# A change to a kernel

A Trainium2 kernel in raw Bass. Each change is traced through the code before it is run; then its result is given, and at the end why.

## The kernel

This version passes the check below. Parts that the changes do not touch are left out, as marked.

~~~python
import math
from collections import namedtuple
from contextlib import ExitStack, contextmanager
import concourse.bass as bass
from concourse import mybir
ACT = mybir.ActivationFunctionType
ALU = mybir.AluOpType
AXX = mybir.AxisListType.X
F32 = mybir.dt.float32
U8 = mybir.dt.uint8
B_ALL = 32
P = 128
NB = 8
GB = 4
NG = NB // GB
GT = GB * P
L = 77
# ... lines 18 to 21 left out
def sublayer(nc, names):
    with ExitStack() as ctx:
        sems = {}
        nums = []
        for n in names.split():
            h = ctx.enter_context(nc.semaphore(f"{n}_{nc.next_id()}"))
            sems[n] = h
            nums.append(h.num)
        yield namedtuple("Semaphores", sems)(**sems), ctx
        nums.sort()
        first = prev = nums[0]
        for v in nums[1:] + [None]:
            if v is None or v != prev + 1:
                nc.gpsimd.sem_clear(range(first, prev + 1))
                first = v
            prev = v
        nc.all_engine_barrier()
def bc(ap, shape):
    return ap.broadcast_to(shape)
def pe_transpose4(nc, tiles, bank, ident):
    for j, t in enumerate(tiles):
        ins = nc.tensor.transpose(bank[:, j * P:(j + 1) * P], t, ident)
    return ins
def dve_ln_stats(nc, dve, E, s, k, src):
    st, mv = E.ln_stats[k % 2], E.ln_mv[k % 2]
    for b in range(GB):
        ins = nc.vector.bn_stats(st[:, b, :], src[:, b, :])
    ins.then_inc(s.ln_stats, 1)
    dve.wait_ge(s.ln_stats, k + 1)
    for b in range(GB):
        ins = nc.vector.bn_aggr(mv[:, b, :], st[:, b, :])
    ins.then_inc(s.ln_var, 1)
def dve_ln_apply(nc, dve, E, s, k, src, dst, scale=None, shift=None):
    mv, rstd = E.ln_mv[k % 2], E.ln_rstd[k % 2]
    dve.wait_ge(s.ln_std, k + 1)
    nc.vector.reciprocal(rstd[:], E.ln_std[k % 2][:]).then_inc(s.ln_rstd, 1)
    dve.wait_ge(s.ln_rstd, k + 1)
    for b in range(GB):
        ins = nc.vector.tensor_scalar(dst[:, b, :], src[:, b, :], mv[:, b, 0:1], rstd[:, b:b + 1],
                                      ALU.subtract, ALU.mult)
    if scale is not None:
        ins.then_inc(s.ln_core, 1)
        dve.wait_ge(s.ln_core, 2 * k + 1)
        ins = nc.vector.tensor_tensor(dst, dst, bc(scale.unsqueeze(1), [P, GB, P]), ALU.mult)
        ins.then_inc(s.ln_core, 1)
        dve.wait_ge(s.ln_core, 2 * k + 2)
        ins = nc.vector.tensor_tensor(dst, dst, bc(shift.unsqueeze(1), [P, GB, P]), ALU.add)
    return ins
def dve_layernorm(nc, dve, E, s, k, src, dst, scale=None, shift=None):
    dve_ln_stats(nc, dve, E, s, k, src)
    return dve_ln_apply(nc, dve, E, s, k, src, dst, scale, shift)
def act_table(nc, E, func):
    nc.scalar.activation(E.act_warm[:], E.eps5[:], func)
def act_layernorm(nc, act, E, s, k):
# ... lines 76 to 81 stand in the diff
def alloc_common(nc, ctx, E):
    def t(n, s, d=F32):
        return ctx.enter_context(nc.sbuf_tensor(n, s, d))
    E.x = t("x_res", [P, NB, P]); E.r = t("r_res", [P, NB, P]); E.xt = t("x_T", [P, NB * P]); E.ctxT = t("ctx_T", [DC, NB, L])
    E.vmask8 = t("vmask8", [P, NB, L], U8); E.tmask8 = t("tmask8", [P, NB], U8)
    E.act_warm = t("act_warm", [P, 1])
    E.ln_stats = [t(f"ln_stats{i}", [P, GB, 6]) for i in range(2)]
    E.ln_mv = [t(f"ln_mv{i}", [P, GB, 2]) for i in range(2)]
    E.ln_std = [t(f"ln_std{i}", [P, GB]) for i in range(2)]
    E.ln_rstd = [t(f"ln_rstd{i}", [P, GB]) for i in range(2)]
    E.ps = ctx.enter_context(nc.psum_tensor("banks", [P, 8, 512], F32))
# ... lines 93 to 102 stand in the diff
    PB = 2
# ... lines 104 to 371 stand in the diff
    NJ = H * D // P
    CG = GB * L
    proj = [("k", g, j) for g in range(NG) for j in range(NJ)] + [("q", g, j) for g in range(NG) for j in range(NJ)] + \
           [("v", t, 0) for t in range(NB)]
    NU = len(proj)
    with sublayer(nc, "xt_ps xt u_ps ua ud vz pz rb s_ps mx sub ex sm rz nm pt_ps pt zt_ps zt o_ps res w_ld" + LN) as (s, ctx):
        sb = E.scratch(ctx)
        QT = sb("QT", [P, NJ, NB * P]); KT = sb("KT", [P, NJ, NB, 2, L]); VA = sb("VA", [P, NB, H * D])
        MX = sb("MX", [P, 2, H]); SM = sb("SM", [P, 3, H, L]); SU = sb("SU", [P, 2, H]); RZ = sb("RZ", [P, 2, H])
        PT = sb("PT", [P, 2, H, P]); ZT = sb("ZT", [P, 2, NJ * P])
        XB = E.r
        on_act = [u for u in range(NU) if u % 2 == 0]
        on_dve = [u for u in range(NU) if u % 2 == 1]
        def unit_out(u):
# ... lines 386 to 392 left out
        def done(eng, u):
            if u % 2 == 0:
                eng.wait_ge(s.ua, u // 2 + 1)
            else:
                eng.wait_ge(s.ud, u // 2 + 1)
        with nc.Block() as block:
            @block.sync
            def _(sp):
                for dst, src in prefetch:
                    sp.dma_start(dst, src).then_inc(s.w_ld, 16)
# ... lines 403 to 405 left out
            def _(pe):
                for g in range(NG):
                    pe_transpose4(nc, [E.x[:, g * GB + b, :] for b in range(GB)], PS[:, 4 + g, :], E.ident).then_inc(s.xt_ps, 1)
                for u, (kind, a, j) in enumerate(proj):
                    if u >= 4:
                        done(pe, u - 4)
                    if kind == "k":
                        nc.tensor.matmul(PS[:, u % 4, 0:CG], W.wk[:, j * P:(j + 1) * P],
                                         E.ctxT[:, a * GB:(a + 1) * GB, :].rearrange("c b l -> c (b l)"), start=True, stop=True).then_inc(s.u_ps, 1)
                    elif kind == "v":
                        nc.tensor.matmul(PS[0:L, u % 4, :], E.ctxT[:, a, :], W.wv, start=True, stop=True).then_inc(s.u_ps, 1)
                    else:
                        pe.wait_ge(s.xt, a + 1)
                        nc.tensor.matmul(PS[:, u % 4, :], W.wq[:, j * P:(j + 1) * P], E.xt[:, a * GT:(a + 1) * GT],
                                         start=True, stop=True).then_inc(s.u_ps, 1)
                for u in range(NU - 4, NU):
                    done(pe, u)
                def scores(t):
                    if t >= 2:
                        pe.wait_ge(s.sub, t - 1)
# ... lines 426 to 428 left out
                    ins.then_inc(s.s_ps, 1)
                def transposes(t):
                    pe.wait_ge(s.nm, t + 1)
                    for a in range(2):
                        k = 2 * t + a
                        if k >= 2:
                            pe.wait_ge(s.pt, k - 1)
                        for h in range(4):
                            ins = nc.tensor.transpose(PS[0:L, 4 + a, h * P:(h + 1) * P], SM[:, t % 3, 4 * a + h, :], E.ident)
                        ins.then_inc(s.pt_ps, 1)
                def mix(t):
                    if t >= 1:
                        pe.wait_ge(s.zt, t)
                    for a in range(2):
                        pe.wait_ge(s.pt, 2 * t + a + 1)
                        for h in range(4 * a, 4 * a + 4):
                            ins = nc.tensor.matmul(PS[h % 2 * D:(h % 2 + 1) * D, 6, h // 2 * P:(h // 2 + 1) * P], VA[:, t, h * D:(h + 1) * D],
                                                   PT[:, t % 2, h, :], start=True, stop=True)
                    ins.then_inc(s.zt_ps, 1)
                def project(t):
                    pe.wait_ge(s.zt, t + 1)
                    if t >= 1:
                        pe.wait_ge(s.res, t)
                    for j in range(NJ):
                        ins = nc.tensor.matmul(PS[:, 7, 0:P], ZT[:, t % 2, j * P:(j + 1) * P], W.wo[:, j, :], start=j == 0, stop=j == NJ - 1)
                    ins.then_inc(s.o_ps, 1)
# ... lines 455 to 464 left out
            def _(act):
                act_table(nc, E, ACT.Exp)
                for g in range(NG):
                    act.wait_ge(s.xt_ps, g + 1)
                    nc.scalar.copy(E.xt[:, g * GT:(g + 1) * GT], PS[:, 4 + g, :]).then_inc(s.xt, 1)
                for u in on_act:
                    act.wait_ge(s.u_ps, u + 1)
                    if proj[u][0] == "v":
                        act.wait_ge(s.vz, 1)
# ... lines 474 to 505 left out
            def _(dve):
# ... lines 507 to 515 left out
                for i in range(NB + 3):
                    if i < NB:
                        sc = PS[:, 2 * (i % 2):2 * (i % 2) + 2, 0:4 * L].rearrange("p a (h l) -> p a h l", l=L)
# ... lines 519 to 547 left out
def moe(nc, E, kind, coming=(), store=None):
    W, PS = E.w, E.ps
# ... lines 550 to 565 left out
    with sublayer(nc, "rm_stats rm_var rm_m2 rm_ms rm_std rm_rstd tn xt_ps xt cn cn_ps cn_row lg_ps lg m8 m8m rep sel sub ex "
                      "selx den rden wt wt_ps wtT_ps wtT b2_ps acc0 accb b1 "
                      "xo c_ld st h_ps act_done dve_h glu sig gs gl2 lin hid y_ps acc res" + LN) as (s, ctx):
        sb = E.scratch(ctx)
        TN = sb("TN", [P, NB, P]) if rms else None
# ... lines 571 to 576 left out
        T1 = sb("T1", [P, 2, GT]); T2 = sb("T2", [P, 2, GT]); T3 = sb("T3", [P, 2, GT])
        R = sb("R", [P, NB, P])
        CN = sb("CN", [P, NE]); CNR = sb("CNR", [P, NE]); HALF = sb("HALF", [P, P]) if kind == "gated" else None
        b1p = sb("b1p", [P, NE, 2]) if kind == "swiglu" else None
        src = TN if rms else E.x
        with nc.Block() as block:
# ... lines 583 to 681 left out
            def _(act):
# ... lines 683 to 689 left out
                for u, (e, g) in enumerate(units):
# ... lines 691 to 698 left out
                    if kind == "gelu":
                        for j in range(4):
                            act.wait_ge(s.h_ps, first[u] + j + 1)
                            ins = nc.scalar.activation(HT[:, u % 2, j, :], PS[:, (first[u] + j) % 4, :], ACT.Gelu,
                                                       bias=W.b1[:, e, j:j + 1]).then_inc(s.act_done, 1)
# ... lines 704 to 740 left out
            def _(dve):
                if rms:
                    for g in range(NG):
                        st, mv = E.ln_stats[g], E.ln_mv[g]
# ... lines 745 to 901 left out
def l1_attn(nc, E):
    W, PS = E.w, E.ps
    H, D = 16, 8
    with sublayer(nc, "xt_ps xt qk_ps v_ps neg pos ex q v kv_ps kvm ks kvd n_ps den rz zn zt_ps zt o_ps rb res" + LN) as (s, ctx):
        sb = E.scratch(ctx)
        NEGP = sb("NEG", [P, 2 * NG, GT]); Q = sb("Q", [P, 2 * NG, GT])
        V = sb("V", [P, NB, P + 1])
        KVD = sb("KVD", [P, 2, P + H]); KS = sb("KS", [P, NB]); DEN = sb("DEN", [P, 2, H]); RZ = sb("RZ", [P, 2, H])
        ZN = sb("ZN", [P, 2, P]); ZT = sb("ZT", [P, 2, P]); R = E.r
# ... lines 911 to 940 left out
                def project(t):
                    pe.wait_ge(s.zn, t + 1)
                    if t >= 2:
                        pe.wait_ge(s.res, t - 1)
                    else:
                        pe.wait_ge(s.q, 2 * NG)
                    nc.tensor.transpose(PS[:, 4 + t % 2, 0:P], ZN[:, t % 2, :], E.ident).then_inc(s.zt_ps, 1)
                    pe.wait_ge(s.zt, t + 1)
                    o = PS[:, 4 + t % 2, P:2 * P]
                    nc.tensor.matmul(o, ZT[:, t % 2, :], W.wo, start=True, stop=True).then_inc(s.o_ps, 1)
# ... lines 951 to 999 left out
                def normalise(t):
                    dve.wait_ge(s.n_ps, t + 1)
                    n = PS[:, 2 + t % 2, :]
                    nc.vector.tensor_scalar(DEN[:, t % 2, :], n[:, P:P + H], 1e-6, None, ALU.add).then_inc(s.den, 1)
                    dve.wait_ge(s.den, t + 1)
                    nc.vector.reciprocal(RZ[:, t % 2, :], DEN[:, t % 2, :]).then_inc(s.rz, 1)
                    dve.wait_ge(s.rz, t + 1)
                    if t >= 2:
                        dve.wait_ge(s.zt_ps, t - 1)
                    nc.vector.tensor_tensor(ZN[:, t % 2, :].rearrange("p (h d) -> p h d", d=D), n[:, 0:P].rearrange("p (h d) -> p h d", d=D),
                                            bc(RZ[:, t % 2, :].unsqueeze(2), [P, H, D]), ALU.mult).then_inc(s.zn, 1)
# ... lines 1011 to 1028 left out
def xattn16(nc, E):
    W, PS = E.w, E.ps
    H, D = 16, 8
    CG = GB * L
    S = P + D
    with sublayer(nc, "xt_ps xt q_ps q k_ps k v_ps v vz vb pz kd rb s_ps mx sub ex sm rz nm pt_ps pt zt_ps zt o_ps res" + LN) as (s, ctx):
        sb = E.scratch(ctx)
        QT = sb("QT", [P, NG, GT]); KT = sb("KT", [P, NB, L]); VA = sb("VA", [L, NB, P]); VB = sb("VB", [P, 2, H * S])
        KD = sb("KD", [P, 2, H, L]); MX = sb("MX", [P, 2, H]); SM = sb("SM", [P, 3, H, L])
        PT = sb("PT", [P, 2, H, P]); SU = sb("SU", [P, 2, H]); RZ = sb("RZ", [P, 2, H]); ZT = sb("ZT", [P, 2, P])
# ... lines 1039 to 1096 left out
                def project(t):
                    pe.wait_ge(s.zt, t + 1)
                    nc.tensor.matmul(PS[:, 6 + t % 2, P:2 * P], ZT[:, t % 2, :], W.wo, start=True, stop=True).then_inc(s.o_ps, 1)
# ... lines 1100 to 1207 left out
def gla(nc, E):
    W, PS = E.w, E.ps
    H, D, C = 16, 64, 64
    HD = H * D
    NJ = HD // P
# ... lines 1213 to 1220 left out
    with sublayer(nc, "xt_ps xt xn zero pair gb u eg lg la lm sq qc kc ssq ssm lss rn qn kn v0 v1 exs kqd rt dece dec qt kt qdt at s1 oe ot res" + LN) as (s, ctx):
        sb = E.scratch(ctx)
        XN = sb("XN", [P, NB, P])
# ... lines 1224 to 1421 left out
                        nc.vector.tensor_copy((QN if n == "Q" else KN)[:, p], pr).then_inc(s.qc if n == "Q" else s.kc, 1)
# ... lines 1423 to 1461 left out
def ffn(nc, E, post_norm=False):
    W, PS = E.w, E.ps
    NH = 4
    with sublayer(nc, "xn xt_ps xt h_ps hid y_ps xr res po pr" + LN) as (s, ctx):
        sb = E.scratch(ctx)
        XN = sb("XN", [P, NB, P]); HT = sb("HT", [P, NG, NH, GT]); R = sb("R", [P, NB, P])
# ... lines 1468 to 1527 left out
def l2_xattn_in(nc, E, prefetch=(), stores=None, coming=()):
    W, PS = E.w, E.ps
    H, D, TOP = 4, 32, 32
    CG = GB * L
    NRD = TOP // 8
    with sublayer(nc, "xt_ps xt q_ps q k_ps k v_ps v xn tm mb s_ps sc m8 wk sub ex ne nx exn den rden wh aw att at_ps at c_ps ct f_ps f x1 x2 mk bf w_ld st_x c_ld st" + LN) as (s, ctx):
        sb = E.scratch(ctx)
        U = sb("U", [P, NB, P]); FO = sb("FO", [P, NB, 2 * P])
        vmask = sb("vmask", [P, NB, L]); tmask = sb("tmask", [P, NB])
        QT = sb("QT", [P, NG, GT]); KT = sb("KT", [P, NB, L]); V = sb("V", [L, NB, P]); XN = sb("XN", [P, NB, P])
        MB = sb("MB", [P, NB, L]); TM = sb("TM", [P, NB])
        SC = sb("SC", [P, NG, H, GB, L]); WK = sb("WK", [P, H, GB, L]); M8 = sb("M8", [P, NG, NRD, H, GB, 8])
# ... lines 1540 to 1542 left out
        with nc.Block() as block:
# ... lines 1544 to 1630 left out
            def _(dve):
# ... lines 1632 to 1664 left out
                for g in range(NG):
# ... lines 1666 to 1668 left out
                    for r in range(NRD):
                        src = SC[:, g] if r == 0 else WK[:]
# ... lines 1671 to 1697 left out
def s4d_kernel(nc, E, k_dram, prefetch=()):
    W = E.w
    N = 64
# ... lines 1701 to 1703 left out
        sb = E.scratch(ctx)
# ... lines 1705 to 1707 left out
        NR_ = sb("NR", [P, N]); NI = sb("NI", [P, N]); T = [sb(f"T{i}", [P, N]) for i in range(8)]
# ... lines 1709 to 1822 left out
def s4d_conv(nc, E, k_dram, u_dram, y_dram, prefetch):
    PS = E.ps
    DCH = 16
    NCH = P // DCH
    with sublayer(nc, "u_ld t_ld0 t_ld1 ur_ps ur y_ps y y_st w_ld") as (s, ctx):
        sb = E.scratch(ctx)
        U = sb("U", [P, B_ALL, P]); Y = sb("Y", [P, B_ALL, P]); T = sb("T", [P, 2, DCH, P]); UR = sb("UR", [P, B_ALL, P])
        t_ld = [s.t_ld0, s.t_ld1]
        with nc.Block() as block:
            @block.sync
            def _(sp):
                sp.dma_start(U[:], u_dram).then_inc(s.u_ld, 16)
                for c in range(NCH):
                    if c >= 2:
                        sp.wait_ge(s.y_ps, c - 1)
                    src = k_dram[c * DCH:(c + 1) * DCH, :]
# ... lines 1839 to 1880 left out
    ffn(nc, E, post_norm=True)
def l3_attn(nc, E):
    W = E.w
    PS = E.ps
    with sublayer(nc, "xt_ps xt qk_ps qk v_ps v s_ps mx sub ex pt_ps pt z_ps rz zn res" + LN) as (s, ctx):
        sb = E.scratch(ctx)
        QT = sb("QT", [P, 2, GT]); KT = sb("KT", [P, 2, GT]); VA = sb("VA", [P, 2, GB, P + 1])
        nmax = sb("nmax", [P, 2, GB]); SM = sb("SM", [P, 2, GB, P]); PT = sb("PT", [P, 2, GB, P])
        rz = sb("rz", [P, 2, GB]); R = sb("R", [P, NB, P])
        with nc.Block() as block:
# ... lines 1891 to 1938 left out
            def _(dve):
# ... lines 1940 to 1944 left out
                for g in range(NG):
                    sc = PS[:, g, :].rearrange("p (b k) -> p b k", b=GB)
# ... lines 1947 to 1978 left out
        E.weights[layer] = namedtuple("Weights", w)(**w)
    return todo
def load_block(nc, todo):
    with sublayer(nc, "ld_sp ld_act") as (s, ctx):
        with nc.Block() as block:
# ... lines 1984 to 1991 left out
            def _(act):
                part = todo[1::2]
                for dst, src in part:
                    act.dma_start(dst, src).then_inc(s.ld_act, 16)
# ... lines 1996 to 1999 left out
        E = Environment()
        E.weights = {}
# ... lines 2002 to 2017 left out
        E.ident, E.ones_row, E.eps5, E.eps6, E.one = c["ident"], c["ones_row"], c["eps5"], c["eps6"], c["one"]
        E.ln2_20, E.headmask, E.flip = c["ln2_20"], c["headmask"], c["flip"]
# ... lines 2020 to 2077 left out
                run("l3_attn", l3_attn)
                run("l3_xattn", l3_xattn)
                run("l3_ffn", l3_ffn, coming=inputs(bass.ds((i * NB + NB) % B_ALL, NB)),
                    store=[out[:, bass.ds(i * NB + g * GB, GB)] for g in range(NG)])
def layout(i):
    import numpy as np
    col = lambda v: v.reshape(-1, 1)
    row = lambda v: v.reshape(1, -1)
    rep = lambda v: np.broadcast_to(v.reshape(1, -1), (P, v.size))
    split = lambda w: w.reshape(w.shape[0] // P, P, w.shape[1]).transpose(1, 0, 2)
    esplit = lambda w: w.reshape(w.shape[0], w.shape[1] // P, P, w.shape[2]).transpose(2, 0, 1, 3)
    d = {}
    def put(layer, **arrays):
        for k, a in arrays.items():
            d[f"{layer}__{k}"] = a
# ... lines 2093 to 2113 stand in the diff
    put("l0_ffn", scale=rep(g("norm_scale")), gw=g("gate_w"), gb=rep(g("gate_b")),
        w1=g("mlp1_w").reshape(8, P, 256, 2).transpose(1, 0, 3, 2), b1=g("mlp1_b").reshape(8, 2, P, 2).transpose(2, 0, 3, 1),
        w2=esplit(g("mlp2_w")), b2=g("mlp2_b"))
    g = lambda n: i["L1_attn_" + n]
    put("l1_attn", wq=g("Wq").T, wk=g("Wk").T, wv=g("Wv").T, wo=g("Wo").T, bq=col(g("bq")), bk=row(g("bk")), bv=rep(g("bv")), bo=rep(g("bo")))
    g = lambda n: i["L1_xattn_" + n]
    put("l1_xattn", wq=g("w_q"), wk=g("w_k"), wv=g("w_v"), wo=g("w_o"), bq=col(g("b_q")), bk=col(g("b_k")), bv=rep(g("b_v")), bo=rep(g("b_o")))
    g = lambda n: i["L1_ffn_" + n]
    put("l1_ffn", gw=np.concatenate([g("router_w"), g("shared_gate_w")], 1), w1=g("w1").transpose(1, 0, 2), w2=g("w2").transpose(1, 0, 2),
        sgu=g("shared_gate_up"), sd=g("shared_down"))
    g = lambda n: i["L2_attn_" + n]
    put("l2_attn", wq=g("Wq"), wk=g("Wk"), wv=g("Wv"), wg=g("Wg"), bg=rep(g("bg")), wo=split(g("Wo")), ln1w=rep(g("ln1_w")), ln1b=rep(g("ln1_b")),
        ln2w=rep(g("ln2_w")), ln2b=rep(g("ln2_b")), fw1=g("W1"), fb1=g("b1").reshape(4, P).T, fw2=split(g("W2")), fb2=rep(g("b2")))
    g = lambda n: i["L2_xattn_" + n]
# ... lines 2128 to 2183 left out
~~~

## The check

Each version is built for the chip and then run in the instruction-level simulator with its race detector on. The run must end, and the outputs must be finite and agree with the reference within bounds. A version can fail by a data race, a semaphore race, a deadlock, NaN or inf, wrong values, a read of memory that it has not written, or a refusal by the build. The simulator fills memory that was never written with NaN and refuses most reads of bytes that still belong to an earlier tile.

## Change 1, to the kernel above

~~~diff
--- before.py
+++ after.py
@@ -76,6 +76,18 @@
     act.wait_ge(s.ln_var, k + 1)
     nc.scalar.activation(E.ln_std[k % 2][:], E.ln_mv[k % 2][:, :, 1], ACT.Sqrt,
                          bias=E.eps5[:]).then_inc(s.ln_std, 1)
+def act_rstd(nc, act, E, s, k):
+    act.wait_ge(s.ln_var, k + 1)
+    nc.scalar.activation(E.ln_std[k % 2][:], E.ln_mv[k % 2][:, :, 1], ACT.Ln, bias=E.eps5[:]).then_inc(s.ln_std, 1)
+    act.wait_ge(s.ln_std, k + 1)
+    nc.scalar.activation(E.ln_rstd[k % 2][:], E.ln_std[k % 2][:], ACT.Exp, scale=-0.5).then_inc(s.ln_rstd, 1)
+def dve_ln_scale(nc, dve, E, s, k, src, dst):
+    mv, rstd = E.ln_mv[k % 2], E.ln_rstd[k % 2]
+    dve.wait_ge(s.ln_rstd, k + 1)
+    for b in range(GB):
+        ins = nc.vector.tensor_scalar(dst[:, b, :], src[:, b, :], mv[:, b, 0:1], rstd[:, b:b + 1], ALU.subtract, ALU.mult)
+    return ins
+EXP_LN = "natural_log_exp_and_others"
 LN = " ln_stats ln_var ln_std ln_rstd ln_core"
 def grp(x, g):
     return x[:, g * GB:(g + 1) * GB, :]
@@ -93,10 +105,12 @@
     def scratch(c):
         return lambda n, s: c.enter_context(nc.sbuf_tensor(f"{n}_{nc.next_id()}", s, F32))
     E.scratch = scratch
+BF16 = mybir.dt.bfloat16
 def l0_attn(nc, E):
     W, PS = E.w, E.ps
     H, D, DV, VK = 32, 32, 8, 16
     K = P + VK
+    S = DV + 1
     NJ = H * D // P
     NR = H // 8
     N = NB * NR
@@ -104,268 +118,291 @@
     NP = NB // PB
     PTOK = PB * P
     NPR = PB * NR
-    NU = 2 * NJ
-    NPROD = NU + 1
-    S = P + DV
+    HALVES = NB * 2
     SCALE = float(D) ** -0.5
-    with sublayer(nc, "xt_ps xt u_ps rotB rot v vz kz kb_even kb_odd vp s_ps ms mx nx ex rz nm pt_ps pt zt_ps zt o_ps res" + LN) as (s, ctx):
+    TAKE = [["X"], ["K0", "Q0"], ["K1"], ["Q1", "V"], ["K2"], ["Q2"], ["K3"], ["Q3"]]
+    FIRST = ["X", "K0", "Q0", "V", "K1", "Q1", "K2", "Q2", "K3", "Q3"]
+    def due(n):
+        return [(item, n // NPR + 1) for item in TAKE[n % NPR]] if n // NPR + 1 < NP else []
+    with sublayer(nc, "cst xt_ps xt kq_ps raw flip0 flip1 cosm sinm rot v_ps v s_ps mx sub ex pt_ps pt z_ps rz zn zt_ps zt o_ps res" + LN) as (s, ctx):
         sb = E.scratch(ctx)
-        QT = sb("QT", [P, 2, NJ, PTOK]); KT = sb("KT", [P, 2, NJ, PB, P]); KB = sb("KB", [P, 2, NJ // 2, 4, P])
-        RA = sb("RA", [P, 2, PTOK]); RB = sb("RB", [P, 2, PTOK])
-        VA = sb("VA", [P, 2, PB, H * DV]); VP = sb("VP", [P, 2, 16 * S])
-        SM = sb("SM", [P, 3, 8, K]); SV = sb("SV", [P, 2, 8, VK]); MX = sb("MX", [P, 2, 8]); NX = sb("NX", [P, 2, 8])
-        SU = sb("SU", [P, 2, 8]); RZ = sb("RZ", [P, 2, 8])
-        PT = sb("PT", [P, 2, 9, P]); ZT = sb("ZT", [P, 2, P])
+        XT = sb("XT", [P, 2, PTOK])
+        QT = sb("QT", [P, 2, NJ, PTOK]); KT = sb("KT", [P, 2, NJ, PB, K])
+        RAW = sb("RAW", [P, 2, 2, 2, PTOK]); FL = sb("FL", [P, 2, 2, 2, PTOK])
+        VA = sb("VA", [P, 2, PB, H, S])
+        SM = sb("SM", [P, 3, 9, P]); MX = sb("MX", [P, 2, 4, 2])
+        PT = sb("PT", [P, 2, 9, P])
+        RZ = sb("RZ", [P, 2, 2, 8]); ZN = sb("ZN", [P, 2, 2, 8, DV]); ZT = sb("ZT", [P, 2, P])
+        MASK = ctx.enter_context(nc.sbuf_tensor(f"maskb_{nc.next_id()}", [P, 2, K], BF16))
+        IDB = ctx.enter_context(nc.sbuf_tensor(f"identb_{nc.next_id()}", [P, P], BF16))
         R = E.r
-        kb = lambda m: s.kb_odd if m % 2 else s.kb_even
-        def pieces(n):
-            p, i = n // NPR + 1, n % NPR
-            return [(p, u) for u in range(NPROD * i // NPR, NPROD * (i + 1) // NPR)] if p < NP else []
-        FIRST = [(0, u) for u in range(NPROD)]
-        def piece_read(eng, p, u):
-            if u == 0:
-                eng.wait_ge(s.v, p + 1)
+        flips = (s.flip0, s.flip1)
+        order = [(item, 0) for item in FIRST]
+        for n in range(N + 2):
+            if n >= 2:
+                order += [("T0", n - 2), ("T1", n - 2), ("T2", n - 2)]
+            order += due(n)
+        place = {item: k for k, item in enumerate(order)}
+        def ring(item, n):
+            return PS[:, 4 + place[item, n] % 2, :]
+        def ring_free(pe, item, n):
+            k = place[item, n] - 2
+            if k < 0:
+                return
+            before, m = order[k]
+            if before[0] == "T":
+                pe.wait_ge(s.pt, 3 * m + int(before[1]) + 1)
+            elif before == "X":
+                pe.wait_ge(s.xt, m + 1)
+            elif before == "V":
+                pe.wait_ge(s.v, m + 1)
             else:
-                eng.wait_ge(s.rotB, NU * p + u)
+                pe.wait_ge(s.raw, 8 * m + 2 * int(before[1]) + (before[0] == "Q") + 1)
+        def z_of(m):
+            return PS[:, 6 + m % 2, 0:2 * 8 * S].rearrange("p (r h e) -> p r h e", r=2, e=S)
+        def zt_of(m):
+            return PS[:, 6 + m % 2, 256:256 + P]
+        def o_of(t):
+            return PS[:, 7, 384:384 + P]
         with nc.Block() as block:
             @block.tensor
             def _(pe):
-                for g in range(NG):
-                    pe_transpose4(nc, [E.x[:, g * GB + b, :] for b in range(GB)], PS[:, 6 + g, :], E.ident).then_inc(s.xt_ps, 1)
-                def produce(p, u):
-                    k = NPROD * p + u
-                    bank = PS[:, 2 + k % 2, :]
-                    if k >= 2:
-                        piece_read(pe, (k - 2) // NPROD, (k - 2) % NPROD)
-                    pe.wait_ge(s.xt, p * PB // GB + 1)
-                    xt = E.xt[:, p * PTOK:(p + 1) * PTOK]
-                    if u == 0:
+                def produce(item, p):
+                    bank = ring(item, p)
+                    ring_free(pe, item, p)
+                    if item == "X":
                         for b in range(PB):
-                            ins = nc.tensor.matmul(bank[:, b * 256:(b + 1) * 256], xt[:, b * P:(b + 1) * P], W.wv, start=True, stop=True)
+                            ins = nc.tensor.transpose(bank[:, b * P:(b + 1) * P], E.x[:, p * PB + b, :], E.ident)
+                        ins.then_inc(s.xt_ps, 1)
+                    elif item == "V":
+                        for b in range(PB):
+                            ins = nc.tensor.matmul(bank[:, b * 256:(b + 1) * 256], XT[:, p % 2, b * P:(b + 1) * P], W.wv, start=True, stop=True)
+                        ins.then_inc(s.v_ps, 1)
                     else:
-                        j = (u - 1) % NJ
-                        for c, w in enumerate((W.wk, W.wkf) if u <= NJ else (W.wq, W.wqf)):
-                            ins = nc.tensor.matmul(bank[:, c * PTOK:(c + 1) * PTOK], w[:, j * P:(j + 1) * P], xt, start=True, stop=True)
-                    ins.then_inc(s.u_ps, 1)
+                        if item == "K0":
+                            pe.wait_ge(s.xt, p + 1)
+                        w = W.wk if item[0] == "K" else W.wq
+                        for jj in range(2):
+                            j = 2 * int(item[1]) + jj
+                            ins = nc.tensor.matmul(bank[:, jj * PTOK:(jj + 1) * PTOK], w[:, j * P:(j + 1) * P], XT[:, p % 2, :], start=True, stop=True)
+                        ins.then_inc(s.kq_ps, 1)
                 def scores(n):
                     p, t, r = n // NPR, n // NR, n % NR
                     b = t % PB
-                    pe.wait_ge(s.rot, NU * p + NJ + (2 * r + 2 if b == 0 else NJ))
-                    if n % 2 == 0:
-                        pe.wait_ge(kb(n // 2), 64 * (n // 4 + 1))
+                    if b == 0:
+                        pe.wait_ge(s.rot, 2 * (NR * p + r + 1))
                     if n >= 1:
-                        pe.wait_ge(s.ms, n)
+                        pe.wait_ge(s.sub, n)
+                    for i in range(4):
+                        nc.tensor.matmul(PS[:, i, 0:2 * K], IDB[:], MASK[:].rearrange("p a k -> p (a k)"), start=True, stop=False)
                     for jj in range(2):
                         j = 2 * r + jj
-                        nc.tensor.matmul(PS[:, jj, :], QT[:, p % 2, j, b * P:(b + 1) * P],
-                                         KB[:, n // 2 % 2, j % 4].rearrange("p i k -> p (i k)"), start=True, stop=True)
-                    if n == 0:
-                        pe.wait_ge(s.xt, NG)
-                    if n % NR == NR - 1 and t:
-                        pe.wait_ge(s.res, t)
-                    for jj in range(2):
-                        j = 2 * r + jj
-                        ins = nc.tensor.matmul(PS[:, 7, jj * 64:(jj + 1) * 64], QT[:, p % 2, j, b * P:(b + 1) * P], W.vk[:, j, :], start=True, stop=True)
+                        for i in range(4):
+                            ins = nc.tensor.matmul(PS[:, i, jj * K:(jj + 1) * K], QT[32 * i:32 * (i + 1), p % 2, j, b * P:(b + 1) * P],
+                                                   KT[32 * i:32 * (i + 1), p % 2, j, b, :], start=False, stop=True)
                     ins.then_inc(s.s_ps, 1)
-                def mix(n, between):
-                    r, p = n % NR, n % 2
-                    z = PS[:, 6, 0:P]
-                    half = lambda c: [nc.tensor.matmul(z, VP[:, n // 2 % 2, (8 * p + h) * P:(8 * p + h + 1) * P], PT[:, p, h, :],
-                                                       start=p == 0 and h == 0, stop=False) for h in range(4 * c, 4 * c + 4)]
-                    pe.wait_ge(s.nm, n + 1)
-                    for c in range(3):
-                        if c == 2:
-                            for p_, u in between:
-                                produce(p_, u)
-                        k = 3 * n + c
-                        if k >= 2:
-                            pe.wait_ge(s.pt, k - 1)
-                        if c < 2:
-                            for i in range(4):
-                                ins = nc.tensor.transpose(PS[:, 4 + k % 2, i * P:(i + 1) * P], SM[:, n % 3, 4 * c + i, 0:P], E.ident)
+                def weights_T(n, c):
+                    item = f"T{c}"
+                    if c == 0:
+                        pe.wait_ge(s.ex, n + 1)
+                    ring_free(pe, item, n)
+                    for q in range(3):
+                        ins = nc.tensor.transpose(ring(item, n)[:, q * P:(q + 1) * P], SM[:, n % 3, 3 * c + q, :], E.ident)
+                    ins.then_inc(s.pt_ps, 1)
+                def mix(n, c):
+                    r, t, m = n % NR, n // NR, n // 2
+                    p, b = t // PB, t % PB
+                    z = z_of(m)
+                    pe.wait_ge(s.pt, 3 * n + c + 1)
+                    if c == 0:
+                        if n % NPR == 0:
+                            pe.wait_ge(s.v, p + 1)
+                        if n % 2 == 0 and m >= 2:
+                            pe.wait_ge(s.zt, m - 1)
+                            if m % 2:
+                                pe.wait_ge(s.res, m // 2)
+                    for q in range(3):
+                        h = 3 * c + q - 1
+                        if h < 0:
+                            ins = nc.tensor.matmul(z[:, r % 2].rearrange("p h e -> p (h e)"), PT[:, n % 2, 0, :], W.vv[:, r, :], start=True, stop=False)
                         else:
-                            if p == 0:
-                                pe.wait_ge(s.vp, n // 2 + 1)
-                                if n >= 2:
-                                    pe.wait_ge(s.zt, n // 2)
-                            half(0)
-                            ins = nc.tensor.transpose(PS[:, 4 + k % 2, 0:P], SV[:, p].rearrange("p h k -> p (h k)"), E.ident)
-                        ins.then_inc(s.pt_ps, 1)
-                    pe.wait_ge(s.pt, 3 * n + 2)
-                    half(1)
-                    pe.wait_ge(s.pt, 3 * n + 3)
-                    nc.tensor.matmul(z, W.vv[:, r, :], PT[:, p, 8, :], start=False, stop=p == 1).then_inc(s.zt_ps, 1)
+                            ins = nc.tensor.matmul(z[:, r % 2, h, :], PT[:, n % 2, h + 1, :], VA[:, p % 2, b, 8 * r + h, :], start=False, stop=True)
+                    if c == 2:
+                        ins.then_inc(s.z_ps, 1)
+                def out_T(m):
+                    pe.wait_ge(s.zn, m + 1)
+                    nc.tensor.transpose(zt_of(m), ZN[:, m % 2].rearrange("p r h e -> p (r h e)"), E.ident).then_inc(s.zt_ps, 1)
                 def project(t):
                     pe.wait_ge(s.zt, 2 * t + 2)
-                    if t < NB - 1:
-                        pe.wait_ge(s.ms, NR * (t + 1) + 3)
                     for c in range(2):
-                        ins = nc.tensor.matmul(PS[:, 7, 256:256 + P], ZT[:, c, :], W.wo[:, c, :], start=c == 0, stop=c == 1)
+                        ins = nc.tensor.matmul(o_of(t), ZT[:, c, :], W.wo[:, c, :], start=c == 0, stop=c == 1)
                     ins.then_inc(s.o_ps, 1)
-                for p, u in FIRST:
-                    produce(p, u)
-                for n in range(N + 3):
+                pe.wait_ge(s.cst, 3)
+                for item in FIRST:
+                    produce(item, 0)
+                for n in range(N + 4):
                     if n < N:
                         scores(n)
-                    if n < 2:
-                        for p, u in pieces(n):
-                            produce(p, u)
-                    elif n < N + 2:
-                        mix(n - 2, pieces(n) if n < N else [])
-                    if n >= 3 and (n - 3) % NR == NR - 1:
-                        project((n - 3) // NR)
+                    live = 2 <= n < N + 2
+                    if live:
+                        weights_T(n - 2, 0)
+                        weights_T(n - 2, 1)
+                    if n >= 4 and n % 2 == 0:
+                        out_T((n - 4) // 2)
+                    if live:
+                        mix(n - 2, 0)
+                        weights_T(n - 2, 2)
+                        mix(n - 2, 1)
+                    for item, p in due(n):
+                        produce(item, p)
+                    if live:
+                        mix(n - 2, 2)
+                    if n >= 7 and (n - 7) % NR == 0:
+                        project((n - 7) // NR)
             @block.sync
             def _(sp):
-                sp.wait_ge(s.kz, 1)
-                for m in range(2 * NB):
-                    t, c = m // 2, m % 2
-                    sp.wait_ge(s.rot, t // PB * NU + (NJ // 2 if c == 0 and t % PB == 0 else NJ))
-                    if m >= 2:
-                        sp.wait_ge(s.s_ps, 2 * m - 2)
+                for q in range(NP * NR):
+                    sp.wait_ge(s.raw, 2 * q + 2)
+                    if q >= 2:
+                        sp.wait_ge(s.rot, 2 * (q - 1))
                     for i in range(4):
-                        sp.dma_start(KB[D * i:D * (i + 1), m % 2, :, i, :],
-                                     KT[D * i:D * (i + 1), t // PB % 2, 4 * c:4 * c + 4, t % PB, :]).then_inc(kb(m), 16)
-                sp.wait_ge(s.kb_even, 64 * NB)
-                sp.wait_ge(s.kb_odd, 64 * NB)
+                        for o in range(2):
+                            a, b = D * i + 16 * o, D * i + 16 * (1 - o)
+                            sp.dma_start(FL[a:a + 16, q % 2], RAW[b:b + 16, q % 2]).then_inc(flips[q % 2], 16)
+                for f in flips:
+                    sp.wait_ge(f, 128 * (NP * NR // 2))
             @block.scalar
             def _(act):
-                act_table(nc, E, ACT.Exp)
-                for g in range(NG):
-                    act.wait_ge(s.xt_ps, g + 1)
-                    nc.scalar.copy(E.xt[:, g * GT:(g + 1) * GT], PS[:, 6 + g, :]).then_inc(s.xt, 1)
-                def values(m):
-                    t = m // 2
-                    act.wait_ge(s.v, t // PB + 1)
-                    nc.scalar.copy(VP[:, m % 2].rearrange("k (h s) -> k h s", s=S)[:, :, 0:DV],
-                                   VA[:, t // PB % 2, t % PB, (m % 2) * P:(m % 2 + 1) * P].rearrange("k (h d) -> k h d", d=DV)).then_inc(s.vp, 1)
-                def output(m):
-                    act.wait_ge(s.zt_ps, 2 * m + 2)
+                nc.scalar.preload_act_table_set(EXP_LN)
+                def take(item, p):
+                    if item == "V":
+                        return
+                    bank = ring(item, p)
+                    if item == "X":
+                        act.wait_ge(s.xt_ps, p + 1)
+                        if p >= 2:
+                            act.wait_ge(s.kq_ps, 8 * (p - 1))
+                            act.wait_ge(s.v_ps, p - 1)
+                        nc.scalar.copy(XT[:, p % 2, :], bank[:, 0:PTOK]).then_inc(s.xt, 1)
+                        return
+                    r, a = int(item[1]), int(item[0] == "Q")
+                    q = NR * p + r
+                    act.wait_ge(s.kq_ps, 2 * q + a + 1)
+                    if q >= 2:
+                        act.wait_ge(flips[q % 2], 128 * (q // 2))
+                        act.wait_ge(s.cosm, 2 * (q - 1))
+                    bias = W.bq if a else W.bk
+                    for jj in range(2):
+                        ins = nc.scalar.activation(RAW[:, q % 2, a, jj, :], bank[:, jj * PTOK:(jj + 1) * PTOK], ACT.Identity,
+                                                   bias=bias[:, 2 * r + jj:2 * r + jj + 1])
+                    ins.then_inc(s.raw, 1)
+                def out_copy(m):
+                    act.wait_ge(s.zt_ps, m + 1)
                     if m >= 2:
                         act.wait_ge(s.o_ps, m // 2)
-                    nc.scalar.copy(ZT[:, m % 2, :], PS[:, 6, 0:P]).then_inc(s.zt, 1)
-                act.wait_ge(s.vz, 1)
-                values(0)
-                values(1)
-                for e in range(N + 3):
-                    n = e - 2
-                    if 0 <= n < N:
-                        if n >= 2:
-                            act.wait_ge(s.zt_ps, n - 1)
+                    nc.scalar.copy(ZT[:, m % 2, :], zt_of(m)).then_inc(s.zt, 1)
+                for item in FIRST:
+                    take(item, 0)
+                for n in range(N + 8):
+                    live = 2 <= n < N + 2
+                    if live:
                         for c in range(3):
-                            k = 3 * n + c
+                            k = 3 * (n - 2) + c
                             act.wait_ge(s.pt_ps, k + 1)
-                            if c < 2:
-                                nc.scalar.copy(PT[:, n % 2, 4 * c:4 * c + 4, :].rearrange("p h q -> p (h q)"), PS[:, 4 + k % 2, :]).then_inc(s.pt, 1)
-                            else:
-                                nc.scalar.copy(PT[:, n % 2, 8, :], PS[:, 4 + k % 2, 0:P]).then_inc(s.pt, 1)
-                            if c == 0 and n and n % 2 == 0:
-                                output(n // 2 - 1)
-                    elif n == N:
-                        output(n // 2 - 1)
-                    if e < N:
-                        act.wait_ge(s.nx, e + 1)
-                        if e >= 2:
-                            act.wait_ge(s.rz, e - 1)
-                        for h in range(8):
-                            ins = nc.scalar.activation(SM[:, e % 3, h, :], SM[:, e % 3, h, :], ACT.Exp, scale=SCALE,
-                                                       bias=NX[:, e % 2, h:h + 1], accum_out=SU[:, e % 2, h:h + 1])
-                        ins.then_inc(s.ex, 1)
-                    if e == N - 1:
-                        act_layernorm(nc, act, E, s, 0)
-                    if n and n % 2 == 0 and 0 < n < N and n // 2 + 1 < 2 * NB:
-                        values(n // 2 + 1)
-                act_layernorm(nc, act, E, s, 1)
+                            if c == 0 and n >= 4:
+                                act.wait_ge(s.z_ps, n - 3)
+                            nc.scalar.copy(PT[:, n % 2, 3 * c:3 * c + 3, :].rearrange("p h q -> p (h q)"), ring(f"T{c}", n - 2)[:, 0:3 * P]).then_inc(s.pt, 1)
+                            if c == 1 and n >= 4 and n % 2 == 0:
+                                out_copy((n - 4) // 2)
+                    elif n >= 4 and n % 2 == 0 and (n - 4) // 2 < HALVES:
+                        out_copy((n - 4) // 2)
+                    for item, p in due(n):
+                        take(item, p)
+                    if n < N:
+                        act.wait_ge(s.sub, n + 1)
+                        nc.scalar.activation(SM[:, n % 3], SM[:, n % 3], ACT.Exp, scale=SCALE).then_inc(s.ex, 1)
+                    if n >= GB * NR + 6 and (n - GB * NR - 6) % (GB * NR) == 0:
+                        act_rstd(nc, act, E, s, (n - GB * NR - 6) // (GB * NR))
             @block.gpsimd
             def _(pool):
-                nc.gpsimd.memset(KB[:], 0.0).then_inc(s.kz, 1)
-                nc.gpsimd.memset(VP[:], 0.0).then_inc(s.vz, 1)
-                def rotate(p, u):
-                    if u == 0:
-                        return
-                    q = NU * p + u - 1
-                    if p >= 2 and u == 1:
+                for p in range(2):
+                    nc.gpsimd.tensor_copy(KT[:, p, :, :, P:K], bc(W.vk.unsqueeze(2), [P, NJ, PB, VK])).then_inc(s.cst, 1)
+                nc.gpsimd.memset(VA[:, :, :, :, DV:S], 1.0).then_inc(s.cst, 1)
+                for q in range(NP * NR):
+                    p, r = q // NR, q % NR
+                    pool.wait_ge(s.raw, 2 * q + 2)
+                    if p >= 2:
                         pool.wait_ge(s.s_ps, NPR * (p - 1))
-                    pool.wait_ge(s.rotB, q + 1)
-                    out = KT[:, p % 2, u - 1].rearrange("p b k -> p (b k)") if u <= NJ else QT[:, p % 2, u - 1 - NJ, :]
-                    nc.gpsimd.tensor_tensor(out, RA[:, q % 2, :], RB[:, q % 2, :], ALU.add).then_inc(s.rot, 1)
-                for p, u in FIRST:
-                    rotate(p, u)
-                for e in range(N + 1):
-                    n = e - 1
-                    if n >= 0:
-                        pool.wait_ge(s.rz, n + 1)
-                        nc.gpsimd.tensor_tensor(SM[:, n % 3, :, 0:P], SM[:, n % 3, :, 0:P], bc(RZ[:, n % 2, :].unsqueeze(2), [P, 8, P]), ALU.mult)
-                        if n >= 2:
-                            pool.wait_ge(s.pt_ps, 3 * (n - 1))
-                        nc.gpsimd.tensor_tensor(SV[:, n % 2], SM[:, n % 3, :, P:K], bc(RZ[:, n % 2, :].unsqueeze(2), [P, 8, VK]),
-                                                ALU.mult).then_inc(s.nm, 1)
-                    if e < N:
-                        for p, u in pieces(e):
-                            rotate(p, u)
+                    if q == 0:
+                        pool.wait_ge(s.cst, 3)
+                    outs = (KT[:, p % 2, 2 * r:2 * r + 2].rearrange("p j b k -> p (j b) k")[:, :, 0:P],
+                            QT[:, p % 2, 2 * r:2 * r + 2].rearrange("p j (b q) -> p (j b) q", b=PB))
+                    for a in range(2):
+                        nc.gpsimd.tensor_tensor(outs[a], RAW[:, q % 2, a].rearrange("p j (b q) -> p (j b) q", b=PB),
+                                                bc(E.cos.unsqueeze(1), [P, 4, P]), ALU.mult).then_inc(s.cosm, 1)
+                    pool.wait_ge(s.cosm, 2 * q + 2)
+                    pool.wait_ge(s.sinm, q + 1)
+                    for a in range(2):
+                        nc.gpsimd.tensor_tensor(outs[a], outs[a], FL[:, q % 2, a].rearrange("p j (b q) -> p (j b) q", b=PB), ALU.add).then_inc(s.rot, 1)
             @block.vector
             def _(dve):
-                def read(p, u):
-                    k = NPROD * p + u
-                    bank = PS[:, 2 + k % 2, :]
-                    dve.wait_ge(s.u_ps, k + 1)
-                    if u == 0:
-                        if p >= 2:
-                            dve.wait_ge(s.vp, 2 * PB * (p - 1))
-                        nc.vector.tensor_tensor(VA[:, p % 2], bank.rearrange("p (b n) -> p b n", b=PB),
-                                                bc(W.bv.unsqueeze(1), [P, PB, H * DV]), ALU.add).then_inc(s.v, 1)
-                        return
-                    q, j = NU * p + u - 1, (u - 1) % NJ
-                    if q >= 2:
-                        dve.wait_ge(s.rot, q - 1)
-                    biases = (W.bk, W.bkf) if u <= NJ else (W.bq, W.bqf)
-                    for c, (buf, bb, table) in enumerate(zip((RA, RB), biases, (E.cos, E.sin))):
-                        ins = nc.vector.scalar_tensor_tensor(buf[:, q % 2, :].rearrange("p (b q) -> p b q", b=PB),
-                                                             bank[:, c * PTOK:(c + 1) * PTOK].rearrange("p (b q) -> p b q", b=PB), bb[:, j:j + 1],
-                                                             bc(table.unsqueeze(1), [P, PB, P]), ALU.add, ALU.mult)
-                    ins.then_inc(s.rotB, 1)
-                def reciprocal(n):
-                    dve.wait_ge(s.ex, n + 1)
-                    if n >= 2:
-                        dve.wait_ge(s.nm, n - 1)
-                    nc.vector.reciprocal(RZ[:, n % 2, :], SU[:, n % 2, :]).then_inc(s.rz, 1)
+                nc.vector.tensor_copy(MASK[:], bc(E.causal.unsqueeze(1), [P, 2, K]))
+                nc.vector.tensor_copy(IDB[:], E.ident).then_inc(s.cst, 1)
+                def values(p):
+                    dve.wait_ge(s.v_ps, p + 1)
+                    if p >= 2:
+                        dve.wait_ge(s.z_ps, NPR * (p - 1))
+                    nc.vector.tensor_tensor(VA[:, p % 2, :, :, 0:DV], ring("V", p).rearrange("p (b h d) -> p b h d", b=PB, d=DV),
+                                            bc(W.bv.rearrange("p (h d) -> p h d", d=DV).unsqueeze(1), [P, PB, H, DV]), ALU.add).then_inc(s.v, 1)
+                def turn(q):
+                    dve.wait_ge(flips[q % 2], 128 * (q // 2 + 1))
+                    f = FL[:, q % 2].rearrange("p a j (b q) -> p (a j b) q", b=PB)
+                    nc.vector.tensor_tensor(f, f, bc(E.sin.unsqueeze(1), [P, 8, P]), ALU.mult).then_inc(s.sinm, 1)
                 def softmax_in(n):
+                    sc = PS[:, 0:4, 0:2 * K].rearrange("p i (a k) -> p i a k", k=K)
+                    dve.wait_ge(s.s_ps, n + 1)
+                    nc.vector.tensor_reduce(MX[:, n % 2], sc, AXX, ALU.max).then_inc(s.mx, 1)
+                    dve.wait_ge(s.mx, n + 1)
                     if n >= 3:
                         dve.wait_ge(s.pt_ps, 3 * (n - 2))
-                        dve.wait_ge(s.nm, n - 2)
-                    dve.wait_ge(s.s_ps, n + 1)
-                    p = n % 2
-                    nc.vector.tensor_tensor(SM[:, n % 3, :, 0:P], PS[:, 0:2, :].rearrange("p a (i k) -> p (a i) k", k=P),
-                                            bc(E.causal[:, 0:P].unsqueeze(1), [P, 8, P]), ALU.add)
-                    nc.vector.tensor_tensor(SM[:, n % 3, :, P:K], PS[:, 7, 0:P].rearrange("p (h k) -> p h k", k=VK),
-                                            bc(E.causal[:, P:K].unsqueeze(1), [P, 8, VK]), ALU.add).then_inc(s.ms, 1)
-                    if n:
-                        reciprocal(n - 1)
-                    dve.wait_ge(s.ms, n + 1)
-                    nc.vector.tensor_reduce(MX[:, p, :], SM[:, n % 3], AXX, ALU.max).then_inc(s.mx, 1)
-                    dve.wait_ge(s.mx, n + 1)
-                    if n >= 2:
-                        dve.wait_ge(s.ex, n - 1)
-                    nc.vector.tensor_scalar(NX[:, p, :], MX[:, p, :], -SCALE, None, ALU.mult).then_inc(s.nx, 1)
-                for p, u in FIRST:
-                    read(p, u)
-                for n in range(N + 4):
-                    if n >= 4 and (n - 4) % NR == NR - 1:
-                        t = (n - 4) // NR
+                    nc.vector.tensor_tensor(SM[:, n % 3, 0, :].rearrange("p (i a k) -> p i a k", i=4, a=2), sc[:, :, :, P:K],
+                                            bc(MX[:, n % 2].unsqueeze(3), [P, 4, 2, VK]), ALU.subtract)
+                    nc.vector.tensor_tensor(SM[:, n % 3, 1:9, :].rearrange("p (i a) k -> p i a k", a=2), sc[:, :, :, 0:P],
+                                            bc(MX[:, n % 2].unsqueeze(3), [P, 4, 2, P]), ALU.subtract).then_inc(s.sub, 1)
+                def normalise(m):
+                    z = z_of(m)
+                    dve.wait_ge(s.z_ps, 2 * m + 2)
+                    nc.vector.reciprocal(RZ[:, m % 2], z[:, :, :, DV]).then_inc(s.rz, 1)
+                    dve.wait_ge(s.rz, m + 1)
+                    if m >= 2:
+                        dve.wait_ge(s.zt_ps, m - 1)
+                    nc.vector.tensor_tensor(ZN[:, m % 2], z[:, :, :, 0:DV], bc(RZ[:, m % 2].unsqueeze(3), [P, 2, 8, DV]), ALU.mult).then_inc(s.zn, 1)
+                values(0)
+                for r in range(NR):
+                    turn(r)
+                for n in range(N + 8):
+                    if n >= 8 and n % NR == 0:
+                        t = n // NR - 2
                         dve.wait_ge(s.o_ps, t + 1)
-                        nc.vector.tensor_tensor(R[:, t, :], PS[:, 7, 256:256 + P], E.x[:, t, :], ALU.add).then_inc(s.res, 1)
+                        nc.vector.tensor_tensor(R[:, t, :], o_of(t), E.x[:, t, :], ALU.add).then_inc(s.res, 1)
                     if n < N:
                         softmax_in(n)
-                        for p, u in pieces(n):
-                            read(p, u)
-                    if n == N:
-                        reciprocal(n - 1)
-                    if n == NR * GB + NPR:
-                        dve.wait_ge(s.res, GB)
-                        dve_ln_stats(nc, dve, E, s, 0, grp(R, 0))
-                    if n == N + 1:
-                        dve_ln_apply(nc, dve, E, s, 0, grp(R, 0), grp(E.x, 0))
-                dve.wait_ge(s.res, NB)
-                dve_layernorm(nc, dve, E, s, 1, grp(R, 1), grp(E.x, 1))
+                    for item, p in due(n):
+                        if item == "V":
+                            values(p)
+                    if n // NPR + 1 < NP and n % NPR in (3, 5, 6):
+                        turn(NR * (n // NPR + 1) + (3, 5, 6).index(n % NPR))
+                    if n >= NPR and n // NPR < NP and n % NPR == 0:
+                        turn(NR * (n // NPR) + 3)
+                    if n >= 3 and (n - 3) % 2 == 0 and (n - 3) // 2 < HALVES:
+                        normalise((n - 3) // 2)
+                    if n >= GB * NR + 4 and (n - GB * NR - 4) % (GB * NR) == 0:
+                        g = (n - GB * NR - 4) // (GB * NR)
+                        dve.wait_ge(s.res, GB * (g + 1))
+                        dve_ln_stats(nc, dve, E, s, g, grp(R, g))
+                    if n >= GB * NR + 7 and (n - GB * NR - 7) % (GB * NR) == 0:
+                        g = (n - GB * NR - 7) // (GB * NR)
+                        dve_ln_scale(nc, dve, E, s, g, grp(R, g), grp(E.x, g))
 def l0_xattn(nc, E, prefetch=()):
     W, PS = E.w, E.ps
     H, D = 8, 64
@@ -2093,21 +2130,18 @@
     g = lambda n: i["L0_attn_" + n]
     l0 = {}
     for n in "QK":
-        w, b = g("W_" + n).transpose(1, 0, 2), g("b_" + n)
-        l0["w" + n.lower()] = w.reshape(P, 1024)
-        l0["w" + n.lower() + "f"] = w.reshape(P, 32, 2, 16)[:, :, ::-1].reshape(P, 1024)
-        l0["b" + n.lower()] = b.reshape(8, P).T
-        l0["b" + n.lower() + "f"] = b.reshape(32, 2, 16)[:, ::-1].reshape(8, P).T
-    vv = np.zeros((8, 16, 4, 16, 8), np.float32)
-    v = g("virtual_v").reshape(16, 4, 8, 8)
-    vk = np.zeros((4, 32, 8, 4, 16), np.float32)
+        l0["w" + n.lower()] = g("W_" + n).transpose(1, 0, 2).reshape(P, 1024)
+        l0["b" + n.lower()] = g("b_" + n).reshape(8, P).T
+    heads = np.array([8 * r + 4 * a + h for r in range(4) for h in range(4) for a in range(2)])
+    perm = (heads[:, None] * 8 + np.arange(8)[None]).reshape(-1)
+    vk = g("virtual_k").reshape(16, 8, 4, 32).transpose(2, 3, 1, 0)
+    v = g("virtual_v")[:, :, 0].reshape(16, 32, 8)[:, heads].reshape(16, 4, 8, 8)
+    vv = np.zeros((8, 16, 4, 8, 9), np.float32)
     for h in range(8):
-        for r in range(4):
-            vv[h, :, r, 8 * (r % 2) + h, :] = v[:, r, h, :]
-    for h in range(4):
-        vk[h, :, :, h, :] = g("virtual_k").reshape(16, 8, 4, 32)[:, :, h].transpose(2, 1, 0)
-    put("l0_attn", **l0, wv=g("W_V")[:, :, 0].T, bv=rep(g("b_V")), wo=split(g("W_O")[:, 0, :]),
-        vk=vk.reshape(P, 8, 64), vv=vv.reshape(P, 4, P))
+        vv[h, :, :, h, 0:8] = v[:, :, h]
+        vv[h, :, :, h, 8] = 1.0
+    put("l0_attn", **l0, wv=g("W_V")[:, :, 0].T[:, perm], bv=rep(g("b_V").reshape(-1)[perm]), wo=split(g("W_O")[:, 0, :][perm]),
+        vk=vk.reshape(P, 8, 16), vv=vv.reshape(P, 4, 72))
     g = lambda n: i["L0_xattn_" + n]
     put("l0_xattn", wq=g("Wq"), wk=g("Wk"), wv=g("Wv"), wo=split(g("Wo")), bo=rep(g("bo")))
     g = lambda n: i["L0_ffn_" + n]
~~~

### Trace

**Step 1. The diff, hunk by hunk.**
- Helpers: `act_rstd` (Ln, then Exp with scale -0.5) and `dve_ln_scale`, on `ln_std`, `ln_rstd`; the name `EXP_LN`.
- `l0_attn` constants: `S = 9`, `HALVES = 16`, `TAKE`, `FIRST`, `due`. NR = 4, N = 32, NP = 4, NPR = 8, K = 144.
- Semaphores: new set with `cst`, `raw`, `flip0`, `flip1`, `cosm`, `sinm`, `z_ps`, `zn`.
- Buffers: XT, RAW, FL, VA with a ones column, SM of 9 rows, ZN, bf16 MASK and IDB. KB, VP, SV, RA, RB go.
- PSUM: scores in banks 0 to 3, ring in banks 4 and 5, z and zT in 6 and 7, o in bank 7.
- PE: `produce`, `scores`, `weights_T`, `mix`, `out_T`, `project`. SP: 16-partition swaps RAW to FL.
- ACT: `take`, `out_copy`, one Exp per step. Pool: virtual keys, ones, rotary products and sums. DVE: MASK, IDB, `values`, `turn`, `softmax_in`, `normalise`.
- Host layout: head permutation, `vk` of (P, 8, 16), `vv` of (P, 4, 72).

**Step 2. Layer norm helpers.** ACT waits `ln_var >= k + 1`, writes std, waits its own `ln_std >= k + 1`, then writes rstd. DVE waits `ln_rstd >= k + 1`. exp(-0.5 ln(var + eps)) is the reciprocal root. The Trainium skill's ScalarE page puts exp and ln together in `natural_log_exp_and_others`, which is the preloaded set.

**Step 3. Ring.** `order` is the ten FIRST items, then per n the three T items of n-2, then `due(n)`. PE issues T0, T1, T2, then `due(n)` in the same order. Item 0 is X in bank 4, item 1 is K0 in bank 5, item 2 is Q0 in bank 4 after `xt >= 1`. V is item 3, after `raw >= 1`. K1 is item 4, after `raw >= 2`. Q1 is item 5, after `s.v >= 1`. Each wait names the last reader of the same bank, so the ring holds.

**Step 4. RAW and FL.** Each q issues 8 swaps, 128 counts on `flips[q % 2]`. For q = 2, ACT waits `flips[0] >= 128` and `cosm >= 2`, so both readers of slot 0 are finished. SP waits `rot >= 2` before it rewrites FL slot 0. At q = 0 `turn` waits for 128, and q = 2 cannot issue before `rot >= 2`, which follows `sinm`. No swap of another q can fill that count.

**Step 5. Scores.** The mask matmul starts 288 columns in each of four banks, and the row tiles at partitions 0, 32, 64, 96 then add with `start=False` into banks 0, 1, 2, 3. Different row tiles never share a bank. `sub >= n` orders the previous DVE reads. Does the head order agree? Bank i, half jj is head 8r + 4jj + i, which is `8 * r + 4 * a + h` in `heads`. It agrees in VA, `vv` and `wo`.

**Step 6. Banks 6 and 7.** At n = 6 of `mix`, m = 3 in bank 7: it waits `zt >= 2` and `res >= 1`. `project(0)` is issued at trip 7 and `mix(6)` at trip 8, so PE has already issued what DVE needs. `project(t)` waits `zt >= 2t + 2`, after the ACT read of zT in bank 7. For t = 7 it is at trip 35, inside `range(N + 4)`, and DVE reads it at trip 36, inside `range(N + 8)`. In z the virtual matmul sets the bits of 72 columns with `start=True` and the eight heads add to them; the odd r clears bits only, leaving the even r's data.

**Step 7. Constants and `cst`.** PE begins with `pe.wait_ge(s.cst, 3)`. The increments are counted by line:
- Pool: `for p in range(2): nc.gpsimd.tensor_copy(KT...).then_inc(s.cst, 1)`, two.
- Pool: `nc.gpsimd.memset(VA[:, :, :, :, DV:S], 1.0).then_inc(s.cst, 1)`, one.
- DVE: `nc.vector.tensor_copy(IDB[:], E.ident).then_inc(s.cst, 1)`, one.

The total is 4 and the wait asks for 3. Pool alone gives 3 with no IDB; DVE plus Pool's two copies also gives 3 with the memset unfinished. The architecture page of the Trainium skill says engines have independent streams that synchronise only through semaphores. At kernel start nothing orders DVE's copy against Pool's three. So two different sets of increments can meet PE's wait.

**Step 8. Pool's own wait.** At q = 0 `pool.wait_ge(s.cst, 3)` follows `raw >= 2`. Its own three increments can meet it, or two of its own and DVE's one. Does `raw` order DVE first? `raw` comes from ACT after PE's K0 and Q0, which stand behind PE's ambiguous wait, so DVE's copy may still be open. This wait is ambiguous too.

**Step 9. Does data also race?** PE first reads IDB and MASK in `scores(0)`, after `rot >= 2`. Pool increments `rot` after `sinm >= 1`, from DVE's `turn(0)`, issued after MASK and IDB on a strict FIFO engine whose Vector ops drain between one another. That chain puts IDB and MASK first. VA's ones column is read in `mix(0, 0)`, far later, behind Pool's later `rot` increments. The bytes are probably ordered; the fault is the counter itself.

**Step 10. Remaining places.** The VA memset and KT copies have strides that fold to at most three free dims. The tensor_tensor operands in `softmax_in` and `values` have three free dims. GpSimd touches only SBUF. RAW and FL take 16 KiB together where KB took 16 KiB, and VP, SV, RA and RB, which also go, outweigh the other new buffers, so space does not grow. The values of `E.causal` are left out; a -inf would give NaN through the identity matmul, but no printed line shows that. No cyclic wait appears in the first trips: PE FIRST needs `raw`, `raw` for q = 2 needs `cosm` of q = 0, and that needs only `raw >= 2` and `cst`.

**Step 11. Weighing.** The wait for 3 of 4 increments from two unordered engines is met at PE's first instruction, before any score. It holds on every schedule, whereas the other doubts rest on unseen lines. The expected report is a semaphore race on `cst`.

Verdict before the run: it fails with a semaphore race (chance of passing: 8 in 100).

### Result

The version failed with a semaphore race.

~~~text
SemaphoreRace: PE (I-664) waits for semaphore $130 cst_616 >= 3, which can be met by Pool (I-2769) (incremented it to 1), Pool (I-2770) (incremented it to 2), Pool (I-2771) (incremented it to 3) and also by Pool (I-2769) (incremented it to 1), Pool (I-2770) (incremented it to 2), DVE (I-2896) (incremented it to 4): on hardware the wait may pass after either.
~~~

## Trying a fix

Step 7 found it: for PE (I-664), `cst_616 >= 3` is met by Pool's I-2769, I-2770, I-2771, or by the first two plus DVE's I-2896. Step 8 finds the same slip in Pool's wait. Both waits must count all four increments.

~~~diff
--- before.py
+++ after.py
@@ -238,5 +238,5 @@
                         ins = nc.tensor.matmul(o_of(t), ZT[:, c, :], W.wo[:, c, :], start=c == 0, stop=c == 1)
                     ins.then_inc(s.o_ps, 1)
-                pe.wait_ge(s.cst, 3)
+                pe.wait_ge(s.cst, 4)
                 for item in FIRST:
                     produce(item, 0)
@@ -335,5 +335,5 @@
                         pool.wait_ge(s.s_ps, NPR * (p - 1))
                     if q == 0:
-                        pool.wait_ge(s.cst, 3)
+                        pool.wait_ge(s.cst, 4)
                     outs = (KT[:, p % 2, 2 * r:2 * r + 2].rearrange("p j b k -> p (j b) k")[:, :, 0:P],
                             QT[:, p % 2, 2 * r:2 * r + 2].rearrange("p j (b q) -> p (j b) q", b=PB))
~~~

Only four increments of `cst` exist, so a wait for 4 has one possible set. None of the four producers stands behind PE or Pool's later wait, so no cycle arises, and space is unchanged. No other semaphore in `l0_attn` is incremented by two compute engines. The remaining risk is a fault that the stop at PE's first wait hid, in the ring, in the values of `E.causal`, or in unseen lines. Chance of passing: 80 in 100.

The patched version stopped with an error in the simulator.

~~~text
RuntimeError: I-702: start=False matmul into banks outside an open accumulation group in that PSUM bank (none started, already stopped, or the data belongs to another group): missing start=True?
~~~

### A second try, on top of the first

The semaphore race is gone; the run now reaches a fault that it hid. I-702 is a `start=False` matmul without an open group. In `scores`, the mask matmul opens one group over 288 columns of each bank. The first `jj` then adds to columns 0 to 143 with `stop=True`, which ends the bank's group, so the second `jj` adds to columns 144 to 287 after the end. Counted from I-664 (PE's `cst` wait), I-702 falls at the end of the first `jj` or the start of the second. The change brought both lines. The repair here stops each bank only at `jj == 1`. `mix` has the same slip: one virtual matmul opens 72 columns, and all eight heads stop it. There only `h == 7`, the last, may stop.

~~~diff
--- before.py
+++ after.py
@@ -200,5 +200,5 @@
                         for i in range(4):
                             ins = nc.tensor.matmul(PS[:, i, jj * K:(jj + 1) * K], QT[32 * i:32 * (i + 1), p % 2, j, b * P:(b + 1) * P],
-                                                   KT[32 * i:32 * (i + 1), p % 2, j, b, :], start=False, stop=True)
+                                                   KT[32 * i:32 * (i + 1), p % 2, j, b, :], start=False, stop=jj == 1)
                     ins.then_inc(s.s_ps, 1)
                 def weights_T(n, c):
@@ -227,5 +227,5 @@
                             ins = nc.tensor.matmul(z[:, r % 2].rearrange("p h e -> p (h e)"), PT[:, n % 2, 0, :], W.vv[:, r, :], start=True, stop=False)
                         else:
-                            ins = nc.tensor.matmul(z[:, r % 2, h, :], PT[:, n % 2, h + 1, :], VA[:, p % 2, b, 8 * r + h, :], start=False, stop=True)
+                            ins = nc.tensor.matmul(z[:, r % 2, h, :], PT[:, n % 2, h + 1, :], VA[:, p % 2, b, 8 * r + h, :], start=False, stop=h == 7)
                     if c == 2:
                         ins.then_inc(s.z_ps, 1)
~~~

Each score bank now has one opening and one closing matmul, and each `z` half closes at its ninth. No other matmul enters the bank of an open group: the ring is in banks 4 and 5, and `out_T` and `project` meet the other `z` bank or a closed group. DVE reads only after `s_ps` or `z_ps`, which the closing matmuls precede or carry. Later faults and the unseen `E.causal` remain the risk. Chance of passing: 80 in 100.

The patched version passed the check.

The pass bears out both repairs: the full count on `cst` and one stop per group. Waiting for 4 cures the semaphore race, though PE's first transposes now also wait for the `VA` memset, which they do not read. The stop flags satisfy the simulator's group rule; on a chip, where the patched version was not run, they change nothing. Neither Pool's raised wait nor the `mix` hunk was tested alone, so the need for either is not proven.

## Why change 1 failed

The message's rule decides the race: a wait must not be meetable by different increments. In the kernel before the change each such setup semaphore, `kz` or `vz`, had one increment from one engine.

The runs showed a second fault. In the simulator `start=False` matmuls such as these need an open group in their PSUM bank, and `stop=True` ends that group. The earlier `mix` put its only possible stop on its last matmul.

On a chip both likely harm nothing. PE's first reads of MASK, IDB and KT follow `rot >= 2`. Pool raises `rot` after its own earlier writes and after `sinm`, which DVE raises in `turn(0)`, with `values(0)` between that and the IDB copy. The Trainium skill has each Pool core finish its share of one instruction before the next, completion needing all eight, and its PSUM page measures no effect of the stop flag: the `has_written` bits stay set until the next start. Not run.

The trace in hindsight. Step 7 decided the first run and holds. Steps 5 and 6 followed the start flags and the bits but did not test the stop flags, where the second fault lay. One statement in step 9 is false: "Vector ops drain between one another". By the VectorE page a next op that is not held starts earlier, and the drain is no fence for data. The chain it supports still likely holds, since `turn(0)`, which raises `sinm`, is a later Vector op on a strict FIFO engine. Step 8's second ambiguous wait is not in the message; the patched version raises it to 4 as well. The doubts of step 10 over the left-out values of `E.causal`, the operand shapes and the space are settled for the simulator by the pass.

To carry over. When one setup semaphore collects increments from several engines, add up all of them and compare with each wait: a threshold below the total, with the engines unordered, can be met by different sets. Where several matmuls share one opening matmul in a bank and write the same quadrants, let only the last one stop the group.
